# A change to a kernel

A Trainium2 kernel in Tile. Each change is traced through the code before it is run; then its result is given, and at the end why.

## The inputs

From the reference program:

~~~python
kernel_name = 'mk_prb_d1_jaxref_r2_013e1a'
_drawn_inputs = setup_inputs
def setup_inputs(seed: int=0):
    np.random.seed(seed)
    _w = jnp.asarray
    def _L0_attn_setup():
        import jax, jax.numpy as jnp
        import numpy as np
        H = 2048
        D = H // 4
        key = jax.random.key(seed)
        k1, k2, k3, k4, k5 = jax.random.split(key, 5)
        x = jax.random.normal(k1, (4, 2048, H), dtype=jnp.float32)
        s_in = 1.0 / np.sqrt(H)
        Wqkv = jax.random.normal(k2, (H, 3 * D), dtype=jnp.float32) * s_in
        bqkv = jax.random.normal(k3, (3 * D,), dtype=jnp.float32) * 0.01
        Wo = jax.random.normal(k4, (D, H), dtype=jnp.float32) * (1.0 / np.sqrt(D))
        bo = jax.random.normal(k5, (H,), dtype=jnp.float32) * 0.01
        return {'x': x, 'Wqkv': Wqkv, 'bqkv': bqkv, 'Wo': Wo, 'bo': bo}
    _L0_attn_in = _L0_attn_setup()
    def _L0_ffn_setup():
        import jax, jax.numpy as jnp
        import numpy as np
        IN_F = 2048
        OUT_F = 2048
        RANK = 8
        NUM_EXPERTS = 64
        TOP_K = 16
        ROUTER_DIM = 16
        ALPHA = 32
        SCALING = ALPHA / TOP_K
        BOTTLENECK = NUM_EXPERTS * RANK
        key = jax.random.key(seed)
        ks = jax.random.split(key, 5)
        x = jax.random.normal(ks[0], (4, 2048, IN_F), dtype=jnp.float32)
        bound_a = float(np.sqrt(6.0 / IN_F))
        A_w = jax.random.uniform(ks[1], (BOTTLENECK, IN_F), jnp.float32, -bound_a, bound_a)
        B_w = jax.random.normal(ks[2], (OUT_F, BOTTLENECK), dtype=jnp.float32) * 0.02
        Wq_w = jax.random.normal(ks[3], (ROUTER_DIM, IN_F), dtype=jnp.float32) * 0.02
        keys = jax.random.normal(ks[4], (NUM_EXPERTS, ROUTER_DIM), dtype=jnp.float32) * 0.01
        return {'x': x, 'A_w': A_w, 'B_w': B_w, 'Wq_w': Wq_w, 'keys': keys}
    _L0_ffn_in = _L0_ffn_setup()
    _d = {'L0_attn_x': _L0_attn_in['x'], 'L0_attn_Wqkv': _L0_attn_in['Wqkv'], 'L0_attn_bqkv': _L0_attn_in['bqkv'], 'L0_attn_Wo': _L0_attn_in['Wo'], 'L0_attn_bo': _L0_attn_in['bo'], 'L0_ffn_A_w': _L0_ffn_in['A_w'], 'L0_ffn_B_w': _L0_ffn_in['B_w'], 'L0_ffn_Wq_w': _L0_ffn_in['Wq_w'], 'L0_ffn_keys': _L0_ffn_in['keys']}
    _x0 = _d['L0_attn_x']
    _d['L0_attn_x'] = jax.random.normal(jax.random.fold_in(jax.random.key(seed), 1), (2, 2048, 2048), dtype=_x0.dtype)
    del _x0
    return _d
def setup_inputs(seed=0):
    import zlib
    import numpy as np
    out = dict(_drawn_inputs(seed))
    spreads = {}
    factors = {'L0_attn_bqkv': 5.802, 'L0_attn_bo': 5.737}
    for name, (base, spread) in spreads.items():
        noise = np.random.default_rng([zlib.crc32(name.encode()), seed]).standard_normal(out[name].shape)
        drawn = base * np.exp(spread * noise) if base else spread * noise
        out[name] = jnp.asarray(drawn.astype(out[name].dtype))
    for name, factor in factors.items():
        out[name] = (out[name] * factor).astype(out[name].dtype)
    return out
~~~

## The kernel

This version passes the check below. Parts that the changes do not touch are left out, as marked.

~~~python
from contextlib import ExitStack
import concourse.bass as bass
import concourse.tile as tile
from concourse import mybir
from concourse.masks import make_identity
from concourse._compat import with_exitstack
F32 = mybir.dt.float32
FR = mybir.dt.float32r
AF = mybir.ActivationFunctionType
ALU = mybir.AluOpType
AX = mybir.AxisListType
PSUM = bass.MemoryType.PSUM
DRAM = bass.MemoryType.DRAM
P = 128
C = 2048
NCH = C // P
D = 512
ND = D // P
NE = 64
RANK = 8
RD = 16
TOPK = 16
T = 512
NT = T // P
VH = (D + RD) // 2
# ... lines 26 to 32 stand in the diff
    def __init__(self, pool, *tags):
        self.pool, self.tags, self.n = pool, tags, 0
    def __call__(self, shape, dtype, name):
        t = self.tags[self.n % len(self.tags)]
        self.n += 1
        n = 1
        for k in shape[1:]:
            n *= k
        whole = self.pool.tile([shape[0], n], dtype, name=name, tag=t, bufs=1)
        flat = whole[:, :n]
        if len(shape) == 2:
            return flat
        axes = [f"a{j}" for j in range(len(shape) - 1)]
        sizes = dict(zip(axes[1:], shape[2:]))
        return flat.rearrange(f"p ({' '.join(axes)}) -> p {' '.join(axes)}", **sizes)
PASSES = ((1, 0), (0, 1), (0, 0))
@with_exitstack
def attn_ffn_kernel(ctx: ExitStack, tc, x, xT, wq, wv, wob, bqk, bv, bo, keysT, out):
    nc = tc.nc
    NTOK = x.shape[0]
    SEQ = 2048
    NB = NTOK // T
    BPB = SEQ // T
    NK = SEQ // P
    KC = 2 * ND
    HC = NCH // 2
    NFP = 6
    dram = ctx.enter_context(tc.tile_pool(name="scratch", bufs=1, space=DRAM))
    const = ctx.enter_context(tc.tile_pool(name="const", bufs=1))
    sb = ctx.enter_context(tc.tile_pool(name="sb", bufs=1))
# ... lines 63 to 65 left out
    def wide(*js):
        return Ring(sb, *(f"G{j}" for j in js))
    def half(*js):
        return Ring(sb, *(f"H{j}" for j in js))
    def mid(*js):
        return Ring(sb, *(f"h{j}" for j in js))
    order = [(f"B{j}", 1024) for j in range(37)] + [(f"G{j}", 17 * 64) for j in range(10)]
    order += [(f"h{j}", 9 * 64) for j in range(4)] + [(f"H{j}", 512) for j in range(9)]
    for tag, words in order:
        sb.tile([P, words], F32, name=f"slot{tag}", tag=tag, bufs=1)
    def acc():
        return psum.tile([P, T], F32, name="acc", tag="acc", bufs=7)
    def misc(shape=None):
        return psum.tile(shape or [P, T], F32, name="misc", tag="misc", bufs=1)
# ... lines 80 to 84 left out
    def behind(*keys):
        ctx_ = ExitStack()
        for k in keys:
            ctx_.enter_context(tc.issue_after(last[k].ins))
        return ctx_
    def split_hi(hi, src):
        nc.scalar.copy(hi, src)
    def split_lo(lo, src, hi, eng=None):
        return (eng or nc.vector).tensor_tensor(lo, src, raw(hi), ALU.subtract)
    def product(ps, st, mv, first, end):
        for n, (a_, b_) in enumerate(PASSES):
            last["pe"] = nc.tensor.matmul(
                ps, st(a_), mv(b_), start=first and n == 0, stop=end and n == 2
# ... lines 98 to 100 left out
    q_d = [scratch(f"q_d{i}_", ND) for i in range(NB)]
    k_d = [scratch(f"k_d{i}_", ND) for i in range(NB)]
    v_d = [scratch(f"v_d{i}_", NT) for i in range(NB)]
    oz_d = [dram.tile([2, ND, P, T], F32, name=f"oz_d{i}") for i in range(NB)]
    sq_d = [[dram.tile([P, HC * P], F32, name=f"sq_d{k}_{fp}") for fp in range(NFP)] for k in range(4)]
    sv_d = [[dram.tile([P, HC // 2, VH], F32, name=f"sv_d{k}_{g}") for g in range(2)] for k in range(4)]
    tw_d = [[dram.tile([P, 2, 2, T], F32, name=f"tw_d{p}_{kk}") for kk in range(ND)] for p in range(2)]
# ... lines 108 to 115 left out
        pending.clear()
    r_xh = big(*range(22))
    r_xs = big(22, 23, 24)
# ... lines 119 to 125 stand in the diff
    r_gT = half(3)
# ... lines 127 to 138 stand in the diff
    def rstd(dst, var, n):
        ve = const.tile([P, NT], F32, name="ve", bufs=2)
        nc.vector.tensor_scalar(ve[:, :n], var, EPS, None, ALU.add)
        nc.gpsimd.tensor_tensor(dst, ve[:, :n], nhalf[:, :n], ALU.pow)
    def row_stats(mv, xs, parts, st):
        for xt in xs:
            for h in range(xt.shape[1] // 512):
                nc.vector.bn_stats(st[:, parts, :], xt[:, h * 512 : (h + 1) * 512])
                parts += 1
        if parts == 4:
            nc.vector.bn_aggr(mv, st)
        return parts
    def stats_steps(i, r, cols, out):
        mv = const.tile([P, NT, 2], F32, name="mv", bufs=2)
        def rows(t):
            st = const.tile([P, 4, 6], F32, name="st6", bufs=2)
            parts = 0
            for c in range(C // cols):
                xs = r([P, cols], F32, "xs")
                r0 = i * T + t * P
                nc.sync.dma_start(xs, x[r0 : r0 + P, c * cols : (c + 1) * cols])
                parts = row_stats(mv[:, t, :], [xs], parts, st)
        def finish_():
            mr = const.tile([P, 2, NT], F32, name="mr", bufs=2)
            nc.vector.tensor_copy(mr[:, 0, :], mv[:, :, 0])
            rstd(mr[:, 1, :], mv[:, :, 1], NT)
            pt = misc([2 * NT, P])
            nc.tensor.transpose(pt, mr.rearrange("p a t -> p (a t)"), ident)
            ts = const.tile([2 * NT, P], F32, name="ts", bufs=1)
            nc.scalar.copy(ts, pt)
            sd = dram.tile([2 * NT, P], F32, name=f"sd{i}")
            nc.sync.dma_start(sd, ts)
            mb = r_mb([P, 2, T], F32, "mb")
            nc.sync.dma_start(
                mb.rearrange("p a t -> p (a t)"),
                sd.rearrange("a b -> (a b)").unsqueeze(0).to_broadcast([P, 2 * T]),
            )
            out[i] = mb
        return [lambda t=t: rows(t) for t in range(NT)] + [finish_]
    mbs = {}
    def norm(i, mb):
        xn = []
        for c in range(NCH):
            xc = r_xc([P, T], F32, "xc")
            nc.sync.dma_start(xc, xT[c * P : (c + 1) * P, i * T : (i + 1) * T])
            nc.vector.tensor_tensor(xc, xc, mb[:, 0, :], ALU.subtract)
            nc.vector.tensor_tensor(xc, xc, mb[:, 1, :], ALU.mult)
            xh = r_xh([P, 2, T], FR, "xh")
            split_hi(xh[:, 0, :], xc)
            split_lo(xh[:, 1, :], xc, xh[:, 0, :])
            xn.append(xh)
        return xn
    def weights(src, shape, eng=None):
        ws = r_ws([P, *shape], F32, "ws")
        last["sp"] = nc.sync.dma_start(ws, src)
        wh = r_wh([P, 2, *shape], FR, "wh")
        split_hi(wh[:, 0], ws)
        last["dve"] = split_lo(wh[:, 1], ws, wh[:, 0], eng)
        return wh
    def values_out(i, t, h, r, qr, ps, u=None):
# ... lines 199 to 215 stand in the diff
        return weights(wv[h, ch, :, cc : cc + 2, :], [2, VH], eng)
    def router_in():
# ... lines 218 to 224 stand in the diff
            for c2 in range(NCH // 2):
                wh = wv_piece(h, c2)
                for cc in range(2):
                    c = 2 * c2 + cc
                    for t in range(NT):
                        sl = slice(t * P, (t + 1) * P)
                        product(
# ... lines 232 to 237 stand in the diff
        return qr
    def first_block():
        xs0 = [r_xs, r_xs, r_xs] + [big(j) for j in range(16, 21)]
        xn = [r_xh([P, 2, T], FR, "xh") for c in range(NCH)]
        rows, mv = {}, const.tile([P, NT, 2], F32, name="mv", bufs=2)
        rs = const.tile([P, NT], F32, name="rs")
        def load(t, cols):
            rows[t] = [xs0[2 * t + c]([P, 1024], F32, "xs") for c in range(2)]
            for c in range(2):
                for h in range(1024 // cols):
                    a = h * cols
                    nc.sync.dma_start(
                        rows[t][c][:, a : a + cols],
                        x[t * P : (t + 1) * P, c * 1024 + a : c * 1024 + a + cols],
                    )
        def normal(t):
            st = const.tile([P, 4, 6], F32, name="st6", bufs=2)
            row_stats(mv[:, t, :], rows[t], 0, st)
            rstd(rs[:, t : t + 1], mv[:, t, 1:2], 1)
        def scale(t):
            for c in range(2):
                for h in range(2):
                    v = rows[t][c][:, h * 512 : (h + 1) * 512]
                    nc.vector.tensor_scalar(
                        v, v, mv[:, t, 0:1], rs[:, t : t + 1], ALU.subtract, ALU.mult
                    )
        def turn(t, g0=0, g1=NCH // 4):
            sl = slice(t * P, (t + 1) * P)
            for g in range(g0, g1):
# ... lines 267 to 271 left out
                for part in range(2):
                    for j in range(4):
                        hi, lo = (xn[4 * g + j][:, a, sl] for a in range(2))
# ... lines 275 to 279 left out
        def piece(c2, h, eng=None):
# ... lines 281 to 303 left out
        ps = [acc() for t in range(NT)]
# ... lines 305 to 312 left out
        for c2 in range(3):
# ... lines 314 to 317 left out
        for c2 in range(3, N2):
# ... lines 319 to 325 left out
        qr = router_in()
# ... lines 327 to 329 left out
        for c2 in range(N2):
# ... lines 331 to 334 left out
        for c2 in range(N2):
# ... lines 336 to 339 left out
        ps = [acc() for t in range(NT)]
        for c2 in range(N2):
# ... lines 342 to 353 left out
    def choose(qT):
# ... lines 355 to 361 left out
        wk = r_wk([P, NT, NE], F32, "wk")
# ... lines 363 to 381 left out
    def gates(i, wk):
        pg = misc([P, NT // 2, P])
        for u in range(NT // 2):
            nc.tensor.transpose(
                pg[:, u, :], wk[:, 2 * u : 2 * u + 2, :].rearrange("p t e -> p (t e)"), ident
            )
        gT = r_gT([P, NT // 2, P], F32, "gT")
        nc.scalar.copy(gT, pg)
        gd = dram.tile([NE, RANK, T], F32, name=f"gd{i}")
        for t in range(NT):
            g = gT[NE * (t % 2) : NE * (t % 2 + 1), t // 2, :]
            nc.sync.dma_start(
                gd[:, :, t * P : (t + 1) * P], g.unsqueeze(1).to_broadcast([NE, RANK, P])
            )
        return gd.rearrange("e r t -> (e r) t")
# ... lines 397 to 400 left out
    def feature_out(i, f, ps, gx, u=None):
# ... lines 402 to 424 left out
    def ftile(i, f, xn, gx, then=None):
        ps = acc()
        kind, dc = divmod(f, ND)
        fh, n = divmod(dc, 2)
        whole = []
        for ch in range(2):
            w = r_wu([P, HC, P], F32, "wu")
            last["sp"] = nc.sync.dma_start(w.rearrange("p k f -> p (k f)"), wq[fh, ch, 2 * kind + n])
            whole.append(w)
            for c4 in range(2):
                ws = w[:, 4 * c4 : 4 * c4 + 4, :]
                wh = r_wh([P, 2, 4, P], FR, "wh")
                split_hi(wh[:, 0], ws)
                last["dve"] = split_lo(wh[:, 1], ws, wh[:, 0])
                for cc in range(4):
                    c = ch * HC + 4 * c4 + cc
                    product(
                        ps, lambda a: wh[:, a, cc, :], lambda b: xn[c][:, b, :],
                        c == 0, c == NCH - 1,
                    )
        flush()
        feature_out(i, f, ps, gx)
        return whole
    def four_sums(w00, w01, w10, w11, dst):
        tt = nc.gpsimd.tensor_tensor
        tt(w11, w10, w11, ALU.add)
        tt(w10, w00, w10, ALU.subtract)
        tt(w00, w11, w00, ALU.subtract)
        tt(w01, w01, w00, ALU.subtract)
        with behind("store"):
            for k, w in enumerate((w11, w00, w10, w01)):
                nc.sync.dma_start(dst(k), w)
    def value_sums_in(m):
        w = {}
        for fh in range(2):
            for ch in range(2):
                w[fh, ch] = r_ws([P, 2, VH], F32, "ws")
                nc.sync.dma_start(w[fh, ch], wv[fh, ch, :, 2 * m : 2 * m + 2, :])
        return w
    def value_sums(m, w):
        four_sums(
            w[0, 0], w[0, 1], w[1, 0], w[1, 1],
            lambda k: sv_d[k][m // 2][:, 2 * (m % 2) : 2 * (m % 2) + 2, :],
        )
# ... lines 469 to 478 stand in the diff
    pieces = [
        (j, ph, it, g)
        for j in PAIRS for ph in PHASES for it in ITEMS[ph] for g in range(2 if it == "V" else 1)
    ]
    ready = {}
    def fetch(n):
        if n >= len(pieces):
            return
        j, ph, it, g = pieces[n]
        w = WHERE[ph]
        if it == "V":
            shape = [P, HC // 2, VH]
            src = sv_d[w][g] if isinstance(w, int) else wv[w][:, 4 * g : 4 * g + 4, :]
        else:
            shape = [P, HC * P]
            src = sq_d[w][it] if isinstance(w, int) else wq[w][it]
        ws = r_pw(shape, F32, "pw")
        last["sp"] = nc.sync.dma_start(ws, src)
        hi, lo = (r_ph(shape, FR, "pw") for a in range(2))
# ... lines 498 to 504 stand in the diff
        def load(cp):
            t = big(group[cp])([P, 2, T], F32, "xq")
            c0 = (ch * HC + 2 * cp) * P
            i = 2 * j + a
            nc.sync.dma_start(
                t, xT[c0 : c0 + 2 * P, i * T : (i + 1) * T].rearrange("(k p) t -> p k t", p=P)
            )
# ... lines 512 to 518 stand in the diff
            [lambda cp=cp: norm(cp) for cp in range(NCP)],
        )
    def split_steps(j, ph, ch, a):
        def one(cp):
            t = xg[j, ch, a, cp]
            hi, lo = (r_t([P, 2, T], FR, "t") for k in range(2))
            split_hi(hi, t)
            split_lo(lo, t, hi)
            tsp[j, ph, cp] = hi, lo
        return [lambda cp=cp: one(cp) for cp in range(NCP)]
    def sum_steps(j, eng, to, x0, x1, op):
        def one(cp):
            eng.tensor_tensor(xg[(j, *to, cp)], xg[(j, *x0, cp)], xg[(j, *x1, cp)], op)
        return [lambda cp=cp: one(cp) for cp in range(NCP)]
    def mixed(*lists):
        n = max(map(len, lists))
        return [
            st for k in range(n) for ls in lists
            for st in ls[k * len(ls) // n : (k + 1) * len(ls) // n]
        ]
# ... lines 539 to 575 stand in the diff
        i0, i1 = 2 * j, 2 * j + 1
        if it == "V":
            t_of = [(t, p[:, :VH]) for t, p in enumerate(ps)]
            X_, Y_ = XV, YV
            if ph == "P1":
                X_[j] = r_xv([P, NT, VH], F32, "xv")
            if ph == "P5":
                Y_[j] = [r_yv([P, 2, VH], F32, "yv") for k in range(2)]
            x_at = lambda t: X_[j][:, t, :]
            y_at = lambda t: Y_[j][t // 2][:, t % 2, :]
        else:
            t_of = [(it, ps)]
            if ph == "P1" and it % 2 == 0:
                XU[j, it // 2] = r_xu([P, 2, T], F32, "xu")
            if ph == "P5" and it % 2 == 0:
                g = GROUPS[0 if j % 2 else 3]
                YU[j, it // 2] = big(g[it // 2])([P, 2, T], F32, "yu")
            x_at = lambda f: XU[j, f // 2][:, f % 2, :]
            y_at = lambda f: YU[j, f // 2][:, f % 2, :]
        def result(i, h, n, p, u):
            if it == "V":
                values_out(i, n, h, r_vs, qr, p, u)
            else:
                feature_out(i, ND * (n // 2) + 2 * h + n % 2, p, gx, u)
        if it == "V" and ph in ("P2", "P3"):
            for n, p in t_of:
                u = x_at(n) if ph == "P2" else y_at(n)
                nc.vector.tensor_tensor(qr[:, n, :RD], p[:, :RD], u[:, :RD], ALU.add)
# ... lines 604 to 619 left out
    def phase(j, ph, n):
        steps = beside(j, ph)
        ops = [tsp[j, ph, cp] for cp in range(NCP)]
        qr, gx = None, {}
        i = 2 * j + (ph in ("P3", "P7"))
        for m, it in enumerate(ITEMS[ph]):
            ps = [acc() for t in range(NT)] if it == "V" else acc()
            for g in range(2 if it == "V" else 1):
                w = ready.pop(n)
                n += 1
                if it != "V":
# ... lines 631 to 635 left out
                else:
                    for cc in range(HC // 2):
                        c = g * HC // 2 + cc
                        for t in range(NT):
                            sl = slice(t * P, (t + 1) * P)
                            product(
                                ps[t][:, :VH], lambda a: ops[c // 2][a][:, c % 2, sl],
                                lambda b: w[b][:, cc, :], c == 0, c == HC - 1,
                            )
                fetch(n + 1)
            flush()
# ... lines 647 to 669 stand in the diff
            nc.sync.dma_start(raw(t), k_d[b * BPB + kb][dc])
            kt[b, kb, dc] = t
    def load_q(blk):
        for dc in range(ND):
            t = r_qt([P, 2, T], FR, "qt")
            nc.sync.dma_start(raw(t), q_d[blk][dc])
            qt[blk, dc] = t
    xn, qr = first_block()
# ... lines 678 to 684 stand in the diff
            pairs = [(1, True), (0, False), (3, True), (2, False), (5, True), (4, False)]
# ... lines 686 to 696 stand in the diff
                if k == 1:
                    qT = router(qr)
                if k == 2:
                    wk = choose(qT)
                if k == 4:
                    gf = gates(i, wk)
            if f >= 2 * ND:
                gx[f - 2 * ND] = gate(gf, f - 2 * ND)
            with behind("sp", "pe"):
                for st in todo.get(k, []):
                    st()
            if k == 3 * ND - 1 and i == 0:
                nxt = norm(1, mbs[1])
            if k == 8 and i:
# ... lines 711 to 718 stand in the diff
                flat = lambda w: w.rearrange("p k f -> p (k f)")
                four_sums(*(flat(w) for w in held[0] + held[1]), lambda n: sq_d[n][fp])
            if fh == 1 and vsum:
                value_sums(*vsum)
# ... lines 723 to 729 stand in the diff
    r_yv = mid(2, 3)
    r_vs = mid(0, 1)
    r_ev = big(27, 28, 29, 9)
# ... lines 733 to 738 stand in the diff
                sA, sB, sC, sD = GROUPS
                r_kt = big(*sC, *sB, *T_SLOTS[:8])
                r_qt = big(*sD, 6, 7, 8, 9)
            if j == PAIRS[-1] and ph == "P4":
# ... lines 743 to 746 left out
    s_slots = [*sA, *T_SLOTS[8:], 27, 28]
    r_sp = big(*s_slots)
    r_M = half(0, 1)
    r_mt = half(2)
    r_mq = half(3)
    r_mbc = half(4)
# ... lines 753 to 759 stand in the diff
    ones = mid(2)([P, P], F32, "ones")
    nc.vector.memset(ones, 1.0)
    onesr = const.tile([P, P], FR, name="onesr")
    nc.scalar.copy(onesr, ones)
    NQ = T // 32
    mr32 = const.tile([P, 32], F32, name="mr32")
    nc.vector.memset(mr32, 0.0)
    mrT = const.tile([P, 32], F32, name="mrT")
    mhl = const.tile([32 + NQ, 32], FR, name="mhl")
    nc.vector.memset(raw(mhl), 0.0)
    pick = const.tile([32 + NQ, NQ], F32, name="pick")
    nc.vector.tensor_tensor(
        pick, ident[: 32 + NQ, :NQ], ident[: 32 + NQ, 32 : 32 + NQ], ALU.add
    )
    def score(s):
        blk, k = divmod(s, NK)
        b = blk // BPB
        ps = acc()
        sl = slice((k % NT) * P, (k % NT + 1) * P)
        for dc in range(ND):
            product(
                ps, lambda a: kt[b, k // NT, dc][:, a, sl], lambda c: qt[blk, dc][:, c, :],
                dc == 0, dc == ND - 1,
            )
        if s % 2 == 0:
            S[s + 1] = r_sp([P, 2, T], F32, "sp")
            st = S[s + 1][:, 0, :]
# ... lines 787 to 789 left out
        S[s] = st
# ... lines 791 to 795 left out
    def maxes(blk):
# ... lines 797 to 815 left out
        M[blk] = mq
    def spread(blk):
        pm = misc()
        nc.tensor.matmul(
            pm, onesr[: 32 + NQ], M[blk].rearrange("p a i -> p (a i)"), start=True, stop=True
        )
        M[blk] = r_mbc([P, T], F32, "mbc")
        nc.scalar.copy(M[blk], pm)
    def soft(s):
        blk, k = divmod(s, NK)
        st = S[s]
        nc.vector.tensor_tensor(st, st, M[blk], ALU.subtract)
        nc.scalar.activation(st, st, AF.Exp, scale=SCALE)
        ph = r_ph([P, 2, T], FR, "ph")
        split_hi(ph[:, 0, :], st)
        split_lo(ph[:, 1, :], st, ph[:, 0, :])
        pt_[s] = ph
        if k == 1:
            L[blk] = r_L([P, T], F32, "L")
            nc.vector.tensor_tensor(L[blk], S[s - 1], st, ALU.add)
        elif k > 1:
            nc.vector.tensor_tensor(L[blk], L[blk], st, ALU.add)
    def weigh(s):
        blk, k = divmod(s, NK)
        b = blk // BPB
        if k == 0:
# ... lines 842 to 867 stand in the diff
    NH = T // TH
    NA = TH // P
    tw, S_, U, xo, bo_bc = {}, {}, {}, {}, {}
    X = {}
    def combos(p, kk):
        w0, w1, t12 = (r_tw([P, 2, T], F32, "tw") for a in range(3))
        nc.sync.dma_start(w0, wob[:, kk, 2 * p : 2 * p + 2, :])
        nc.sync.dma_start(w1, wob[:, ND + kk, 2 * p : 2 * p + 2, :])
        nc.gpsimd.tensor_tensor(t12[:, 0, :], w0[:, 1, :], w0[:, 0, :], ALU.subtract)
        nc.gpsimd.tensor_tensor(t12[:, 1, :], w1[:, 1, :], t12[:, 0, :], ALU.subtract)
        nc.gpsimd.tensor_tensor(w1[:, 1, :], w1[:, 1, :], w0[:, 1, :], ALU.subtract)
        nc.gpsimd.tensor_tensor(w1[:, 0, :], t12[:, 1, :], w1[:, 0, :], ALU.subtract)
# ... lines 880 to 899 stand in the diff
            t = r_x([P, ND, TH], F32, "xz")
            nc.sync.dma_start(
                t, oz_d[2 * j + a][b, :, :, h * TH : (h + 1) * TH].rearrange("k p t -> p k t")
            )
            X[g, a, b] = t
    def stationary(q, step):
        g = q % (NB // 2 * NH)
        x = {(a, b): X[g, a, b] for a in range(2) for b in range(2)}
        if step == "P2":
            X[g, "S1"] = r_x([P, ND, TH], F32, "xz")
            nc.vector.tensor_tensor(X[g, "S1"], x[1, 0], x[1, 1], ALU.add)
        if step == "P6":
            nc.vector.tensor_tensor(x[1, 0], x[0, 0], x[1, 0], ALU.subtract)
            nc.vector.tensor_tensor(x[0, 0], X[g, "S1"], x[0, 0], ALU.subtract)
        if step == "P3":
            nc.vector.tensor_tensor(x[0, 1], x[0, 1], x[0, 0], ALU.subtract)
        src = {
            "P1": x[0, 0], "P2": x[0, 1], "P6": x[0, 0], "P5": X.get((g, "S1")),
            "P3": x[0, 1], "P7": x[1, 0], "P4": x[1, 1],
        }[step]
        hi, lo = (r_s([P, ND, TH], FR, "s") for a in range(2))
        split_hi(hi, src)
        split_lo(lo, src, hi)
        S_[q, step] = (hi, lo)
    def load_bo(p):
        t = r_bo([P, 2, T], F32, "bo_bc")
# ... lines 926 to 942 left out
    def finish(q, t, a, c, ps, op=ALU.add):
# ... lines 944 to 946 left out
    def multiply(q, step, t, ps=None):
        p = q // (NB // 2 * NH)
        sl = slice(t * P, (t + 1) * P)
        more = ps is not None
        ps = ps if more else acc()
        for kk in range(ND):
            st, mv = S_[q, step], tw[p, step, kk]
# ... lines 954 to 960 left out
    def combine(q, step, t, ps):
# ... lines 962 to 970 left out
        elif step == "P6":
            nc.vector.tensor_tensor(u, u, ps, ALU.add)
        elif step == "P5":
            if t == 0:
                unit[1] = r_u([P, NA, T], F32, "u")
            v = unit[1][:, t, :]
            nc.vector.tensor_tensor(v, u, ps, ALU.add)
            for a in range(2):
                nc.gpsimd.tensor_tensor(xo[q, t, a, 1], xo[q, t, a, 1], v, ALU.add)
        elif step == "P3":
            finish(q, t, 0, 1, ps)
        elif step == "P7":
            nc.vector.tensor_tensor(u, u, ps, ALU.add)
            nc.gpsimd.tensor_tensor(xo[q, t, 1, 0], xo[q, t, 1, 0], u, ALU.add)
            finish(q, t, 1, 1, ps)
        elif step == "P4":
            finish(q, t, 1, 0, ps, ALU.subtract)
    NG = NB // 2 * NH
    unit = {}
    jobs = [(q, step) for q in range(2 * NG) for step in STEPS]
    def ahead(n):
        if n >= len(jobs):
            return
        q, step = jobs[n]
        if step == "P1":
            load_x(q % NG) if q < 2 * NG else None
        stationary(q, step)
# ... lines 998 to 1004 stand in the diff
            score(s)
            if k == 3 and blk + 1 < NB:
                load_q(blk + 1)
            if blk % BPB == BPB - 1 and k % NT == NT - 1 and blk + 1 < NB:
                load_k(blk // BPB + 1, k // NT)
        if s % 8 == 3 and pending:
            with behind("sp"):
                flush()
        if LAG < s < LAG + 8 * 2 * ND and s % 8 == 4:
            n = (s - LAG) // 8
            with behind("sp"):
                combos(n // ND, n % ND)
# ... lines 1017 to 1052 stand in the diff
            residual(q, t, 0, 0)
        bank = {}
# ... lines 1055 to 1061 stand in the diff
            for t in range(NA):
                ps = multiply(q, step, t, bank.get(t) if step == "P2" else None)
                if step == "P1":
                    bank[t] = ps
                combine(q, step, t, ps)
            if n + 3 + 7 * q >= 3:
# ... lines 1068 to 1077 stand in the diff
    from concourse.bass_utils import run_bass_kernel_spmd
    x = np.ascontiguousarray(inputs["L0_attn_x"]).reshape(-1, C)
    ntok = x.shape[0]
    wqkv = np.asarray(inputs["L0_attn_Wqkv"])
    bqkv = np.asarray(inputs["L0_attn_bqkv"])
# ... lines 1083 to 1085 left out
    stat = np.concatenate([wqkv[:, : 2 * D], a_t], axis=1)
    stat = stat.reshape(2, NCH // 2, P, 3, 2, 2, P).transpose(4, 0, 3, 5, 2, 1, 6)
    stat = stat.reshape(2, 2, 6, P, NCH // 2 * P)
    vr = np.concatenate([wq_t, wqkv[:, 2 * D :]], axis=1)
    vr = vr.reshape(2, NCH // 2, P, 2, VH).transpose(3, 0, 2, 1, 4)
    ob = np.concatenate([np.asarray(inputs["L0_attn_Wo"]), b_t], axis=0)
    ob = ob.reshape(2, 2, 2, P, C // T, T).transpose(3, 1, 0, 2, 4, 5)[:, :, ::-1]
    ob = ob.reshape(P, 2 * ND, C // T, T)
    data = {
        "x": x,
        "xT": x.T,
        "wq": stat,
# ... lines 1098 to 1104 stand in the diff
    data = {f"in_{k}": np.ascontiguousarray(v) for k, v in data.items()}
    nc = bacc.Bacc("TRN2", target_bir_lowering=False, num_devices=1, dynamic_dma_scratch_size=1024)
    args = [nc.dram_tensor(k, v.shape, mybir.dt.from_np(v.dtype), kind="ExternalInput").ap() for k, v in data.items()]
# ... lines 1108 to 1111 left out
    return np.asarray(r.results[0]["out_y"]).reshape(np.asarray(inputs["L0_attn_x"]).shape)
~~~

## The check

Each version is built for the chip and then run in the instruction-level simulator with its race detector on. The run must end, and the outputs must be finite and agree with the reference within bounds. A version can fail by a data race, a semaphore race, a deadlock, NaN or inf, wrong values, a read of memory that it has not written, or a refusal by the build. The simulator fills memory that was never written with NaN and refuses most reads of bytes that still belong to an earlier tile. Tile gives a tile its slot at its first write; tiles of one tag take their slots in the order in which the code first writes them, while other ready work may be reordered; a deadlock over slots is found when the kernel is built. The race detector takes semaphore waits and drains, with what follows from them, as order. Queue order serves between TensorE's matmuls and transposes, except in the row-tile case below; on another engine it does not order a compute instruction's write after an earlier compute instruction's read, whatever the distance. It also counts as data races, when nothing orders them, two engines on one PSUM bank and 32-partition quadrant, reads included; two matmuls from different row tiles of one tiling mode into one bank and quadrant; and two Pool instructions in which different Q7 cores both read or both write the same 16 partitions, the cores being counted from each operand's start partition. A wait on an engine's compute instruction covers its earlier compute instructions. Most reads of SBUF or PSUM bytes last written under another tensor's name are refused, padding included.

## Change 1, to the kernel above

~~~diff
--- before.py
+++ after.py
@@ -26,7 +26,7 @@
 EPS = 1e-5
 SCALE = 1.0 / (512.0 ** 0.5)
 LOW = -3.0e38
-LAG = 19
+LAG = 20
 def raw(ap):
     return ap.bitcast(F32)
 class Ring:
@@ -119,7 +119,7 @@
     r_mb = big(25, 26)
     r_ev = big(27, 28, 29)
     r_xc = Ring(sb, "H7", "H8", "B30", "B31")
-    r_wu = Ring(sb, "B34", "B35", "B36", "G8", "G9", "B32", "B33")
+    r_wu = Ring(sb, "B34", "B35", "G8", "G9", "B36", "B32", "B33")
     r_wh = wide(0, 1, 2, 3, 4, 5, 6, 7)
     r_ws = mid(0, 1, 2, 3)
     r_g = half(0, 1, 2)
@@ -127,12 +127,12 @@
     r_qT = half(3)
     r_sc = half(4)
     r_wk = half(5)
-    bv_bc = half(6)([P, D], F32, "bv_bc")
+    bv_sb = const.tile([P, ND], F32, name="bv_sb")
     kblk = const.tile([P, NT, NE], F32, name="kblk")
     bqk_sb = const.tile([P, 2 * ND], F32, name="bqk_sb")
     def constants():
         nc.sync.dma_start(bqk_sb, bqk)
-        nc.sync.dma_start(bv_bc, bv.to_broadcast([P, D]))
+        nc.sync.dma_start(bv_sb, bv)
         nc.gpsimd.memset(kblk, 0.0)
         for t in range(NT):
             nc.sync.dma_start(kblk[32 * t : 32 * t + RD, t, :], keysT)
@@ -199,17 +199,15 @@
         n0 = RD if h == 0 else 0
         at = 0 if h == 0 else VH - RD
         vs = r([P, 2, VH], FR, "vs")
-        v = raw(vs[:, 1, :])
-        b = bv_bc[:, at : at + VH - n0]
         if u is None:
-            nc.vector.tensor_tensor(v[:, n0:], ps[:, n0:VH], b, ALU.add)
+            v = ps
             if h == 0:
                 nc.scalar.copy(qr[:, t, :RD], ps[:, :RD])
         else:
+            v = raw(vs[:, 1, :])
             nc.vector.tensor_tensor(v[:, n0:], ps[:, n0:VH], u[:, n0:], ALU.add)
-            nc.gpsimd.tensor_tensor(v[:, n0:], v[:, n0:], b, ALU.add)
-        split_hi(vs[:, 0, n0:], v[:, n0:])
-        split_lo(vs[:, 1, n0:], v[:, n0:], vs[:, 0, n0:])
+        split_hi(vs[:, 0, n0:], v[:, n0:VH])
+        split_lo(vs[:, 1, n0:], v[:, n0:VH], vs[:, 0, n0:])
         store(v_d[i][t][:, :, at : at + VH - n0], raw(vs[:, :, n0:]))
     def wv_piece(h, c2, eng=None):
         ch, cc = divmod(2 * c2, HC)
@@ -218,7 +216,7 @@
         qr = const.tile([P, NT, 32], F32, name="qr", bufs=1)
         nc.gpsimd.memset(qr, 0.0)
         return qr
-    def values(i, xn):
+    def values(i, xn, steps):
         qr = router_in()
         for h in range(2):
             ps = [acc() for t in range(NT)]
@@ -232,6 +230,9 @@
                             ps[t][:, :VH], lambda a: xn[c][:, a, sl], lambda b: wh[:, b, cc, :],
                             c == 0, c == NCH - 1,
                         )
+                if steps and c2 % 3 == 1:
+                    with behind("sp", "pe"):
+                        steps.pop(0)()
             flush()
             for t in range(NT):
                 values_out(i, t, h, r_ev, qr, ps[t])
@@ -469,10 +470,10 @@
     PHASES = ("P1", "P2", "P6", "P5", "P3", "P7", "P4")
     WHERE = {"P1": (0, 0), "P2": (0, 1), "P4": (1, 1), "P5": 0, "P6": 1, "P7": 2, "P3": 3}
     GROUPS = ((10, 11, 12, 13), (16, 17, 18, 19), (20, 21, 0, 1), (2, 3, 4, 5))
-    T_SLOTS = (14, 15, 30, 31, 22, 23, 24, 34, 35, 36, 32, 33)
+    T_SLOTS = (14, 15, 30, 31, 22, 23, 24, 36, 34, 35, 32, 33)
     PAIRS = range(1, NB // 2)
     NCP = HC // 2
-    xg, tsp, gfs = {}, {}, {}
+    xg, tsp, gfs, stat_steps = {}, {}, {}, {}
     ITEMS = {
         ph: ["V", *range(NFP)] if ph in ("P2", "P3") else [*range(NFP), "V"] for ph in PHASES
     }
@@ -498,7 +499,7 @@
         split_hi(hi, ws)
         last["dve"] = split_lo(lo, ws, hi)
         ready[n] = hi, lo
-    def x_steps(j, ch, a, eng=None):
+    def x_steps(j, ch, a):
         n = 2 * ch + a
         at = {0: 0, 2: 1, 1: 2, 3: 3}[n]
         group = GROUPS[at if j % 2 else 3 - at]
@@ -512,7 +513,7 @@
             xg[j, ch, a, cp] = t
         def norm(cp):
             t, mb = xg[j, ch, a, cp], mbs[2 * j + a]
-            (eng or nc.gpsimd).tensor_tensor(t, t, mb[:, 0:1, :].to_broadcast([P, 2, T]), ALU.subtract)
+            nc.vector.tensor_tensor(t, t, mb[:, 0:1, :].to_broadcast([P, 2, T]), ALU.subtract)
             nc.vector.tensor_tensor(t, t, mb[:, 1:2, :].to_broadcast([P, 2, T]), ALU.mult)
         return (
             [lambda cp=cp: load(cp) for cp in range(NCP)],
@@ -539,37 +540,42 @@
     def beside(j, ph):
         b00, b01, b10, b11 = (0, 0), (0, 1), (1, 0), (1, 1)
         more = j + 1 in PAIRS
+        s0, s1 = stat_steps.get(2 * j + 2), stat_steps.get(2 * j + 3)
         if ph == "P1":
+            t3 = sum_steps(j, nc.vector, b01, b11, b01, ALU.subtract)
             if j > PAIRS[0]:
-                return mixed(split_steps(j, "P2", *b10), x_steps(j, *b11)[1])
-            q = [x_steps(j, *b, nc.vector) for b in (b10, b01, b11)]
+                return mixed(
+                    split_steps(j, "P2", *b10), x_steps(j, *b01)[1], x_steps(j, *b11)[1], t3
+                )
+            q = [x_steps(j, *b) for b in (b10, b01, b11)]
             loads = [st for k in range(3) for st in q[k][0]]
             return loads + mixed(q[0][1], split_steps(j, "P2", *b10)) + mixed(q[1][1], q[2][1])
         if ph == "P2":
+            t3 = sum_steps(j, nc.vector, b01, b11, b01, ALU.subtract) if j == PAIRS[0] else []
             return mixed(
-                sum_steps(j, nc.vector, b01, b11, b01, ALU.subtract),
-                sum_steps(j, nc.vector, b00, b01, b00, ALU.add), split_steps(j, "P6", *b00),
+                t3, sum_steps(j, nc.vector, b00, b01, b00, ALU.add), split_steps(j, "P6", *b00)
             )
         if ph == "P6":
             return mixed(
                 sum_steps(j, nc.vector, b10, b10, b00, ALU.subtract),
                 sum_steps(j, nc.vector, b00, b11, b00, ALU.subtract), split_steps(j, "P5", *b00),
-                stats_steps(2 * j + 2, r_xr, 512, mbs) if more else [],
+                s0[:NT] if more else [],
             )
         if ph == "P5":
-            return mixed(
-                split_steps(j, "P3", *b11),
-                stats_steps(2 * j + 3, r_xr, 512, mbs) if more else [],
-            )
+            steps = mixed(split_steps(j, "P3", *b11), s1[:NT] if more else [])
+            return steps[:2] + s0[NT:] + steps[2:] if more else steps
         if ph == "P3":
             n = x_steps(j + 1, *b00) if more else ([], [])
-            return n[0] + mixed(split_steps(j, "P7", *b01), n[1])
+            steps = mixed(split_steps(j, "P7", *b01), n[1][:2])
+            return n[0] + (s1[NT:] if more else []) + steps
         if ph == "P7":
             n = x_steps(j + 1, *b10) if more else ([], [])
-            return n[0] + mixed(split_steps(j, "P4", *b10), n[1])
+            return n[0] + mixed(split_steps(j, "P4", *b10), n[1][:2])
         if more:
-            n = x_steps(j + 1, *b01)
-            return n[0] + x_steps(j + 1, *b11)[0] + mixed(split_steps(j + 1, "P1", *b00), n[1])
+            return (
+                x_steps(j + 1, *b01)[0] + x_steps(j + 1, *b11)[0] + x_steps(j + 1, *b00)[1][2:]
+                + mixed(split_steps(j + 1, "P1", *b00), x_steps(j + 1, *b10)[1][2:])
+            )
         return []
     XU, YU, XV, YV = {}, {}, {}, {}
     def phase_out(j, ph, it, ps, qr, gx):
@@ -647,23 +653,24 @@
             if it == "V" and ph in ("P2", "P3"):
                 qr = router_in()
             if it == NFP - 2:
+                if qr is not None:
+                    with behind("pe"):
+                        gfs[i] = gates(i, wk)
                 h = ph in ("P7", "P4")
                 gx = {2 * h + k: gate(gfs[i], 2 * h + k) for k in range(2)} if ph in ("P2", "P3", "P7", "P4") else {}
             phase_out(j, ph, it, ps, qr, gx)
-            if qr is not None and it in (0, 1, 3):
+            if qr is not None and it in (0, 1):
                 with behind("pe"):
                     if it == 0:
                         qT = router(qr)
-                    elif it == 1:
+                    else:
                         wk = choose(qT)
-                    else:
-                        gfs[i] = gates(i, wk)
             for st in steps[m * len(steps) // 7 : (m + 1) * len(steps) // 7]:
                 with behind("sp", "pe", "dve"):
                     st()
         return n
     NSTEP = NB * NK
-    kt, qt, S, pt_, M, L, av = {}, {}, {}, {}, {}, {}, {}
+    kt, qt, S, pt_, M, L, av, rl_ = {}, {}, {}, {}, {}, {}, {}, {}
     def load_k(b, kb):
         for dc in range(ND):
             t = r_kt([P, 2, T], FR, "kt")
@@ -678,7 +685,8 @@
     tile_of = lambda fp, fh: ND * (fp // 2) + 2 * fh + fp % 2
     for i in range(2):
         if i:
-            qr = values(i, xn)
+            s2 = stats_steps(2, r_xs, 1024, mbs)
+            qr = values(i, xn, s2[:NT])
         nxt, gx, held, vsum = None, {}, {}, None
         pairs = [(0, True), (1, False), (2, True), (3, False), (4, True), (5, False)]
         if i:
@@ -686,11 +694,11 @@
         order = [(fp, fh, summed) for fp, summed in pairs for fh in range(2)]
         todo = {}
         if i == 0:
-            s1, s2 = stats_steps(1, r_xs, 1024, mbs), stats_steps(2, r_xs, 1024, mbs)
-            todo = {3: s1[:2], 4: s1[2:4], 6: s1[4:], 7: s2[:2], 8: s2[2:4], 10: s2[4:]}
+            s1 = stats_steps(1, r_xs, 1024, mbs)
+            todo = {3: s1[:2], 4: s1[2:4], 7: s1[4:]}
         else:
             s3, q = stats_steps(3, r_xs, 1024, mbs), x_steps(1, 0, 0)
-            todo = {1: s3[:2], 2: s3[2:4], 4: s3[4:] + q[0], 6: q[1]}
+            todo = {1: s3[:2] + s2[4:], 2: s3[2:4], 4: q[0], 5: s3[4:], 6: q[1][:2], 7: q[1][2:]}
         for k, (fp, fh, summed) in enumerate(order):
             f = tile_of(fp, fh)
             with behind("pe"):
@@ -711,8 +719,8 @@
                 r_t = big(*T_SLOTS)
             if k >= 8 and i:
                 split_steps(1, "P1", 0, 0)[k - 8]()
-            if not summed and fh == 0 and (i == 0 or k < 4):
-                m = k // 4 + 3 * i
+            if (i, k) in ((0, 6), (1, 2), (1, 6), (1, 10)):
+                m = 0 if i == 0 else 1 + k // 4
                 vsum = m, value_sums_in(m)
             held[fh] = ftile(i, f, xn, gx)
             if fh == 1 and summed:
@@ -723,7 +731,7 @@
                 vsum = None
         xn = nxt
     r_ph = wide(0, 1, 2, 3, 4, 5)
-    r_pw = wide(7, 8, 9)
+    r_pw = wide(8, 9, 7)
     r_xr = half(7, 8)
     r_xu = big(6, 7, 8)
     r_xv = wide(6)
@@ -733,6 +741,8 @@
     fetch(0)
     fetch(1)
     n = 0
+    for b in range(4, NB):
+        stat_steps[b] = stats_steps(b, r_xr, 512, mbs)
     for j in PAIRS:
         for ph in PHASES:
             if j == PAIRS[-1] and ph == "P7":
@@ -753,7 +763,7 @@
     r_L = half(5, 6)
     r_rl = half(7)
     r_ot = half(8)
-    r_oo = mid(0, 1)
+    r_oo = mid(0, 1, 2)
     r_tw = Ring(sb, "B25", "B26", "B29", "G8", "G9")
     r_ph = wide(0, 1, 2, 3)
     r_vt = wide(4, 5, 6, 7)
@@ -842,26 +852,28 @@
             av[blk] = [acc() for d in range(ND)]
         vt = r_vt([P, 2, D], FR, "vt")
         last["sp"] = nc.sync.dma_start(raw(vt), v_d[b * BPB + k // NT][k % NT])
-        if k == NK - 1:
-            lh, ll = r_ot([P, T], FR, "ls"), mid(3)([P, T], FR, "ls")
-            split_hi(lh, L[blk])
-            split_lo(ll, L[blk], lh)
         ph = pt_[s]
         for d in range(ND):
-            if k == NK - 1 and d == 1:
-                pl = misc()
-                nc.tensor.matmul(pl, onesr, ll, start=True, stop=False)
-                nc.tensor.matmul(pl, onesr, lh, start=False, stop=True)
-                rl = r_rl([P, T], F32, "rl")
-                nc.vector.reciprocal(rl, pl)
             sl = slice(d * P, (d + 1) * P)
             product(
                 av[blk][d], lambda a: vt[:, a, sl], lambda c: ph[:, c, :], k == 0, k == NK - 1
             )
+        if k == NK - 2:
+            lh, ll = r_ot([P, T], FR, "ls"), mid(3)([P, T], FR, "ls")
+            split_hi(lh, L[blk])
+            split_lo(ll, L[blk], lh)
+            with behind("pe"):
+                pl = misc()
+                nc.tensor.matmul(pl, onesr, ll, start=True, stop=False)
+                nc.tensor.matmul(pl, onesr, lh, start=False, stop=True)
+            rl_[blk] = r_rl([P, T], F32, "rl")
+            nc.vector.reciprocal(rl_[blk], pl)
         if k == NK - 1:
+            rl = rl_[blk]
             for d in range(ND):
                 ot = r_oo([P, T], F32, "ot")
                 nc.vector.tensor_tensor(ot, av[blk][d], rl, ALU.mult)
+                nc.scalar.activation(ot, ot, AF.Identity, bias=bv_sb[:, d : d + 1])
                 nc.sync.dma_start(oz_at(blk, 1, d), ot)
     STEPS = ("P1", "P2", "P6", "P5", "P3", "P7", "P4")
     TH = 256
@@ -880,20 +892,24 @@
         store(tw_d[p][kk][:, 0], t12)
         store(tw_d[p][kk][:, 1], w1)
     def moving(p, step, kk):
-        ws = r_wo([P, 2, T], F32, "wo")
-        n = 2 * p
-        if step in ("P1", "P2", "P3"):
-            k0, c = {"P1": (kk, n), "P2": (ND + kk, n), "P3": (ND + kk, n + 1)}[step]
-            nc.sync.dma_start(ws, wob[:, k0 : k0 + 2, c, :])
-        else:
-            a, b = {"P5": (0, 0), "P6": (0, 1), "P4": (1, 0), "P7": (1, 1)}[step]
+        def load():
+            ws = tw[p, step, kk] = r_wo([P, 2, T], F32, "wo")
+            n = 2 * p
+            if step in ("P1", "P2", "P3"):
+                k0, c = {"P1": (kk, n), "P2": (ND + kk, n), "P3": (ND + kk, n + 1)}[step]
+                nc.sync.dma_start(ws, wob[:, k0 : k0 + 2, c, :])
+            else:
+                a, b = {"P5": (0, 0), "P6": (0, 1), "P4": (1, 0), "P7": (1, 1)}[step]
+                for k in range(2):
+                    nc.sync.dma_start(ws[:, k, :], tw_d[p][kk + k][:, a, b, :])
+        def split():
+            ws = tw[p, step, kk]
+            hi, lo = (r_tm[STEPS.index(step)]([P, 2, T], FR, "wb") for k in range(2))
+            split_hi(hi, ws)
+            split_lo(lo, ws, hi)
             for k in range(2):
-                nc.sync.dma_start(ws[:, k, :], tw_d[p][kk + k][:, a, b, :])
-        hi, lo = (r_tm[STEPS.index(step)]([P, 2, T], FR, "wb") for k in range(2))
-        split_hi(hi, ws)
-        split_lo(lo, ws, hi)
-        for k in range(2):
-            tw[p, step, kk + k] = hi[:, k, :], lo[:, k, :]
+                tw[p, step, kk + k] = hi[:, k, :], lo[:, k, :]
+        return load, split
     def load_x(g):
         j, h = divmod(g, NH)
         for a, b in ((0, 0), (0, 1), (1, 0), (1, 1)):
@@ -998,7 +1014,6 @@
     flush()
     for kb in range(2, BPB):
         load_k(0, kb)
-    plan = [(step, kk) for step in STEPS for kk in range(ND)]
     for s in range(NSTEP + LAG):
         blk, k = divmod(s, NK)
         if s < NSTEP:
@@ -1017,36 +1032,42 @@
         if 1 <= blk <= NB:
             if k == 0:
                 maxes(blk - 1)
-            if k == 1:
-                spread(blk - 1)
-        if 0 <= s - LAG + 1 < NSTEP:
-            soft(s - LAG + 1)
+            if k == (1 if blk < NB else 2):
+                with behind("pe"):
+                    spread(blk - 1)
+        if 0 <= s - LAG + 2 < NSTEP:
+            soft(s - LAG + 2)
         if 0 <= s - LAG < NSTEP:
             weigh(s - LAG)
-        e = s - NSTEP - 2
-        if e == 0:
+        e = s - NSTEP
+        if e == -12:
             def slots_of(tags):
                 return Ring(sb, *tags)
             kt_, qt_ = list(r_kt.tags), list(r_qt.tags)
             st_ = list(r_sp.tags)
-            late = [*r_ph.tags, *r_vt.tags]
-            r_x = slots_of(["B25", "B26", "B29", qt_[6], qt_[7], late[5]])
+            st_ = st_[4:] + st_[:4]
+            vt_ = list(r_vt.tags)
+            r_x = slots_of(["B25", "B26", *qt_[6:], *st_[:2]])
+            r_u = slots_of(st_[2:5])
             r_s = slots_of(qt_[:6])
-            slots = kt_ + st_[3:] + late[:5]
+            slots = kt_ + st_[5:] + list(r_ph.tags) + vt_[:3]
             r_tm = [slots_of(slots[4 * n : 4 * n + 4]) for n in range(len(STEPS))]
-            r_wo = slots_of(late[6:8])
-            r_bo = wide(8, 9)
-            r_u = slots_of(st_[:3])
-            r_xo = Ring(sb, "h2", "H3", "H4", "H5", "H6", "H7", "H8", "h3")
-        if 0 <= e < 16 and e % 2 == 0:
-            moving(0, *plan[e])
-        if e == 4:
+            r_wo = Ring(sb, "G9", "B29")
+            r_bo = Ring(sb, "G8", vt_[3])
+            r_xo = half(0, 1, 2, 3, 4, 5, 6, 7)
+        if e in (-12, -8, -4, 0):
+            for kk in range(0, ND, 2):
+                with behind("sp"):
+                    for part in moving(0, STEPS[e // 4 + 3], kk):
+                        part()
+        if e == 2:
             load_bo(0)
             ahead(0)
-        if e == 9:
+        if e == 7:
             ahead(1)
-        if e == 13:
+        if e == 12:
             ahead(2)
+    more = []
     for q in range(2 * NG):
         p = q // NG
         for t in range(NA):
@@ -1055,7 +1076,8 @@
         for n, step in enumerate(STEPS):
             if q == 0 and 1 <= n <= 3:
                 for kk in range(0, ND, 2):
-                    moving(0, STEPS[n + 3], kk)
+                    for part in moving(0, STEPS[n + 3], kk):
+                        part()
             if n < 3:
                 for t in range(NA):
                     residual(q, t, *((0, 1), (1, 1), (1, 0))[n])
@@ -1068,10 +1090,13 @@
                 ahead(7 * q + n + 3)
             if q == NG - 1 and n == 0:
                 load_bo(1)
-            m = n + 7 * q - 7 * (NG - 1) - 1
-            if 0 <= m < 7:
-                for kk in range(0, ND, 2):
-                    moving(1, STEPS[m], kk)
+            m = n + 7 * q - 7 * (NG - 1)
+            if 0 <= m <= 7:
+                for _, split in more:
+                    split()
+                more = [moving(1, STEPS[m], kk) for kk in range(0, ND, 2)] if m < 7 else []
+                for load, _ in more:
+                    load()
 def kernel(**inputs):
     import numpy as np
     import concourse.bacc as bacc
@@ -1098,7 +1123,7 @@
         "wv": vr,
         "wob": ob,
         "bqk": bqkv[: 2 * D].reshape(2 * ND, P).T,
-        "bv": bqkv[2 * D :].reshape(1, D),
+        "bv": bqkv[2 * D :].reshape(ND, P).T,
         "bo": np.asarray(inputs["L0_attn_bo"]).reshape(1, C),
         "keysT": np.asarray(inputs["L0_ffn_keys"]).T,
     }
~~~

### Trace

1. The hunks in order:
- `LAG` goes from 19 to 20.
- `r_wu` and `T_SLOTS` reorder their B and G tags.
- `bv_bc` (tag H6) becomes `bv_sb`, const [128,4].
- `values_out` drops its bias add and, for `u is None`, splits straight from PSUM.
- `values` takes `steps`, run behind `last["sp"]` and `last["pe"]`.
- `x_steps` and `beside` move normalisation to VectorE and spread the statistics differently.
- `phase` moves `gates`. The block loop changes `todo` and the `vsum` points.
- `r_pw` is reordered. `stat_steps` is filled. `r_oo` gains h2.
- `weigh` forms the row sums at `k == NK - 2` and adds `bv_sb` at the end.
- `moving` becomes a load and split pair.
- `soft` runs two steps ahead of `weigh`. `spread` is ordered behind PE.
- The tail rings are rebuilt at `e == -12`, with `moving` at -12, -8, -4 and 0. The `more` list carries the loads of p=1.
- The host reshapes `bv` to [128,4].

2. Is the bias still right? The host array is `reshape(ND, P).T`, so `bv_sb[p,d] = bv[128d+p]`. Output chunk d has feature 128d+p on partition p. `ot` is `av*rl`, and the softmax weights sum to 1, so adding the bias after normalisation equals adding it to every value. ACTIVATE takes a [128,1] pointer bias and computes `func(scale*in+bias)`, as the Trainium skill's ScalarE page says. `constants` writes `bv_sb` by DMA from a [128,4] source. The bias closes.

3. In `values_out` with `u is None`, `v = ps` and the columns `n0:VH` are read. For h=0, n0=16 and VH=264 give 248 columns, which matches `vs[:,0,n0:]`. The subtract has one PSUM input and one SBUF input. VectorE may take one tensor input from PSUM, so the operand is legal. Tile orders the PSUM readers of the bank.

4. Do the row sums include every term? At iteration s, `soft(s-18)` runs before `weigh(s-20)`. When `weigh` has k=14, `soft` has reached k=16, that is, k=0 of the next block; k=15 was done one iteration earlier. `L[blk]` is complete. The next L takes the other slot of H5/H6. `rl_[blk]` is written at k=14 and read at k=15, with its one slot H7 not taken again until 16 steps later. `pt_` holds s-18, s-19 and s-20 in four slots. This place is sound.

5. Is the maximum ready before its first use? `soft` for the first piece of block b runs at s=16b+18, which is k=2 of block b+1. `spread` runs at k=1, or at k=2 for the last block, and stands before `soft` in the iteration. At k=1 the last `soft` of the older block still reads the old `M` after the code of `spread`. The new H4 tile must wait for that subtract; the subtract depends on the old M and its S tile, not on the new M, so it can be scheduled ahead. No cycle appears.

6. The early tail reuses K slots while scoring continues. `kt_` has 4+4+8=16 slots, and batch 1 puts key block kb in slots 4kb to 4kb+3. Key block 0 is last used at NSTEP-13, block 1 at NSTEP-9, block 2 at NSTEP-5 and block 3 at NSTEP-1. `moving` fills `r_tm[0]` at -12, `r_tm[1]` at -8, `r_tm[2]` at -4 and `r_tm[3]` at 0. Each call comes after the last score on those slots, in code order. `STEPS[e // 4 + 3]` gives P1, P2, P6, P5; the main loop adds P3, P7, P4.

7. Does `more` leave an unsplit weight? NG=4·2=8. At q=7, n=0, m=0 loads P1; m=1 splits P1 and loads P2; m=6 loads P4; m=7 (q=8, n=0) splits P4, well before its use at n=6. P1 is split before q=8. The two `r_wo` slots carry kk=0 and kk=2, and are read by the splits before the next loads. This closes.

8. What does P6 read? `moving(0, "P6", kk)` runs `nc.sync.dma_start(ws[:, k, :], tw_d[p][kk + k][:, a, b, :])`. At e=-4, kk=0, k=0 it reads `tw_d[0][0][:, 0, 1, :]`. The printed writer is `combos(p, kk)` through `store(tw_d[p][kk][:, 0], t12)` and `store(tw_d[p][kk][:, 1], w1)`. So every (p, kk) must be visited before this.

9. The visiting line is `if LAG < s < LAG + 8 * 2 * ND and s % 8 == 4`, followed by `n = (s - LAG) // 8` and `combos(n // ND, n % ND)`. The diff does not alter it, yet it uses `LAG`.
- With LAG=19 the range is 20..82. s=20 gives n=1//8=0, s=28 gives 9//8=1, a middle trip s=52 gives 33//8=4, and the last, s=76, gives 57//8=7. All eight pairs are visited.
- With LAG=20 the range is 21..83. s=20 fails `LAG < s`. s=28 gives 8//8=1, s=52 gives 32//8=4, s=76 gives 56//8=7, and s=84 fails the upper bound. Only n=1..7 are visited.
So `combos(0, 0)` is never called.

10. Could another line fill `tw_d[0][0]`? The tiles are made by `dram.tile([P, 2, 2, T], ...)`, which writes nothing. n=4..7 writes `tw_d[1][0..3]`, n=1..3 writes `tw_d[0][1..3]`. No other printed line stores to `tw_d`. The load at e=-4 therefore reads 128 rows of DRAM scratch with no writer, on every schedule. P5, P7 and P4 for kk=0 read the same tile later.

11. Other uses of `LAG` are `NSTEP + LAG`, `s - LAG + 2` and `s - LAG`, traced in steps 4 and 5. The last trip is s=147, so e reaches 19; the conditions e=2, 7 and 12 all occur. `r_xo` takes H0..H7, eight tiles of 512 words, after the loop has finished with M, L and rl.

12. The weighing: the bias, lag depth, slot reuse and deferred splits hold up. The certain fault is the boundary `LAG < s` meeting s=20 exactly, which drops the first combination of output weights. The forecast is a read of never-written scratch at the P6 load; NaN downstream would only follow from it.

Verdict before the run: it reads memory that it has not written, or goes out of bounds (chance of passing: 3 in 100).

### Result

The version deadlocked.

~~~text
DeadlockException: Deadlock detected!
Tile qr_5510 (needed by I-5511, InstMemset from kernel.py::217) is waiting for a slot of tag 'qr' (without tag= or offset=, a tile's tag is its name) of pool 'const' (bufs=1); all of that tag's slots are held by qr_4300.
Tile wu_3720 (needed by I-3721, InstDMACopy from kernel.py::433) is waiting for a slot of tag 'B36' of pool 'sb' (bufs=1); all of that tag's slots are held by t_3716.
Tile pw_3836 (needed by I-3837, InstDMACopy from kernel.py::497) is waiting for a slot of tag 'G7' of pool 'sb' (bufs=1); all of that tag's slots are held by wh_3769.
Tile xq_3885 (needed by I-3886, InstDMACopy from kernel.py::510) is waiting for a slot of tag 'B20' of pool 'sb' (bufs=1); all of that tag's slots are held by xh_2049.
Tile xq_3887 (needed by I-3888, InstDMACopy from kernel.py::510) is waiting for a slot of tag 'B21' of pool 'sb' (bufs=1); all of that tag's slots are held by xh_2056.
Tile xq_3889 (needed by I-3890, InstDMACopy from kernel.py::510) is waiting for a slot of tag 'B0' of pool 'sb' (bufs=1); all of that tag's slots are held by xh_2063.
Tile xq_3891 (needed by I-3892, InstDMACopy from kernel.py::510) is waiting for a slot of tag 'B1' of pool 'sb' (bufs=1); all of that tag's slots are held by xh_2070.
Tile pw_4003 (needed by I-4004, InstDMACopy from kernel.py::497) is waiting for a slot of tag 'G8' of pool 'sb' (bufs=1); all of that tag's slots are held by pw_3878.
Tile pw_3880 (needed by I-3882, InstTensorCopy from kernel.py::91) is waiting for a slot of tag 'G0' of pool 'sb' (bufs=1); all of that tag's slots are held by pw_3797.
Tile xq_3926 (needed by I-3927, InstDMACopy from kernel.py::510) is waiting for a slot of tag 'B2' of pool 'sb' (bufs=1); all of that tag's slots are held by xh_2077.
Tile xq_3928 (needed by I-3929, InstDMACopy from kernel.py::510) is waiting for a slot of tag 'B3' of pool 'sb' (bufs=1); all of that tag's slots are held by xh_2084.
[cut]
~~~

## Trying a fix

The message, cut at its end, has wu_3720 wait for B36, held by t_3716. In block 1, `split_steps` runs before `ftile` at k=8..11. Its eight t tiles end in B24 and B36 since `T_SLOTS` was reordered. The ftile of k=11 makes wu calls 46 and 47; 46 % 7 = 4, and the reordered `r_wu` has B36 there. Its matmuls need that load, but t_3716 stays live until phase P1's matmuls, queued behind them. The xh and wh waits follow from this. The eighth t tag must be one whose last wu is older: B34, call 42 at k=9. Restoring `T_SLOTS` keeps the new `r_wu`, which leaves G8 and G9 to the prefetch. Separately, step 9 found `combos(0, 0)` skipped by `LAG < s`; the bound must include s=20.

~~~diff
--- before.py
+++ after.py
@@ -471,5 +471,5 @@
     WHERE = {"P1": (0, 0), "P2": (0, 1), "P4": (1, 1), "P5": 0, "P6": 1, "P7": 2, "P3": 3}
     GROUPS = ((10, 11, 12, 13), (16, 17, 18, 19), (20, 21, 0, 1), (2, 3, 4, 5))
-    T_SLOTS = (14, 15, 30, 31, 22, 23, 24, 36, 34, 35, 32, 33)
+    T_SLOTS = (14, 15, 30, 31, 22, 23, 24, 34, 35, 36, 32, 33)
     PAIRS = range(1, NB // 2)
     NCP = HC // 2
@@ -1026,5 +1026,5 @@
             with behind("sp"):
                 flush()
-        if LAG < s < LAG + 8 * 2 * ND and s % 8 == 4:
+        if LAG <= s < LAG + 8 * 2 * ND and s % 8 == 4:
             n = (s - LAG) // 8
             with behind("sp"):
~~~

B34 waits only for the sums and store of the pair ended at k=9, as in the version that passed; B36 and B32 return to `r_t` only in P1's own steps, after the last ftile. Combinations run at s=20, 28 to 76, giving n=0..7, and s=84 stays outside. No space is added. The remaining risk is a second slot cycle or race in the left-out lines or the rebuilt tail, which the build had not reached. Chance of passing: 80 in 100.

The patched version passed the check.

The run confirms both hunks together, not each alone, and the patched version was not run on a chip. The patch cures the slot cycle and restores the dropped combination. It gives up the change's order of `T_SLOTS` and adds no other order. "The eighth t tag must be one whose last wu is older" is too strict: placing the split after `held[fh] = ftile(i, f, xn, gx)` would also break the cycle.

## Why change 1 failed

The stated slot rule decides it: tiles of one tag are first written in the order of the code, so a weight tile cannot pass a `t` tile written before it. Before the change, `r_wu` had `"G9"` at index 4, and the eighth `T_SLOTS` entry was 34. For the second fault, the trips that the range and `s % 8 == 4` select together have to give every n from 0 to 7, because a scratch tile holds nothing until a store writes it.

On a chip. The build stops while the instructions are being ordered, so no program exists and nothing reaches a chip.

The trace in hindsight. No step examined the reordered `r_wu` and `T_SLOTS`. Step 1 listed them, and step 12 then declared that slot reuse holds up after only the attention and tail rings had been counted. The two rings share B32 to B36, and no step counted both to k=11 of block 1.

Step 9's arithmetic is correct, and step 10 finds no other printed writer of `tw_d[0][0]`. That is a real second fault by the code, which the patched version mends with `LAG <= s`; no run met it alone. Step 8 asks too much of the order: the P6 load at e=-4 reads only `tw_d[0]`, so the pairs with p=1 need to be visited only before the loads of p=1. Step 12 was wrong to forecast the unwritten read as the result, since a slot deadlock stops the build before any read is simulated. The recounts of the lag, the tail trips and the deferred splits in steps 4, 6, 7 and 11 stand.

To carry over. When a change permutes the tags of a ring that shares slots with another, count both ring indices through the whole stretch in which both rings are in use. Check that no long-lived tile is first written to a tag with `bufs=1` before a short-lived one whose result that tile's readers must wait for.
